# A change to a kernel

A Trainium2 kernel in raw Bass. Each change is traced through the code before it is run; then its result is given, and at the end why.

## The inputs

From the reference program:

~~~python
kernel_name = 'mk_recurrent_d1_jaxref_r2_2a5619'
~~~

The reference program's inputs, by name, type and shape:

~~~text
L0_attn_x: float32 [4, 2048, 512]
L0_attn_W_qkv: float32 [1536, 512]
L0_attn_conv_w: float32 [1536, 1, 4]
L0_attn_W_z: float32 [512, 512]
L0_attn_W_b: float32 [16, 512]
L0_attn_W_a: float32 [16, 512]
L0_attn_dt_bias: float32 [16]
L0_attn_A_log: float32 [16]
L0_attn_W_out: float32 [512, 512]
L0_ffn_W_sw: float32 [512, 8]
L0_ffn_b_sw: float32 [8]
L0_ffn_W1: float32 [8, 512, 2048]
L0_ffn_b1: float32 [8, 2048]
L0_ffn_W2: float32 [8, 2048, 512]
L0_ffn_b2: float32 [8, 512]
~~~

## The kernel

This version passes the check below. Parts that the changes do not touch are left out, as marked.

~~~python
from contextlib import ExitStack
import concourse.bass as bass
from concourse import mybir
from concourse.alu_op_type import AluOpType as ALU
ACT = mybir.ActivationFunctionType
F32 = mybir.dt.float32
F32R = mybir.dt.float32r
BF16 = mybir.dt.bfloat16
I32 = mybir.dt.int32
U32 = mybir.dt.uint32
AX = mybir.AxisListType
P = 128
GELU_R = 2.0 ** 0.5 / 1.41421
STAGES = [
    ("stats", 0), ("heads_tm", 0), ("xn", 0), ("norms", 0), ("rms", "prev"), ("decay_cm", 0), ("tile", 0, 0),
    ("xT", 0), ("oT", "prev"), ("tile", 0, 1), ("gates", 0), ("unit", 0), ("oLo", "prev"), ("tile", 0, 2),
    ("out", "prev"), ("route", 0), ("conv", 0), ("unit", 1), ("tile", 0, 3), ("factor", 0), ("conv", 1),
    ("unit", 2), ("finish", 0), ("softplus", 0), ("conv", 2),
    ("heads_tm", 1), ("norms", 1), ("rms", 0), ("decay_cm", 1), ("tile", 1, 0), ("unit", 3), ("oT", 0),
    ("tile", 1, 1), ("conv", 3), ("oLo", 0), ("unit", 4), ("tile", 1, 2), ("out", 0), ("conv", 4), ("unit", 5),
    ("tile", 1, 3), ("decays", 0), ("unit", 6), ("conv", 5), ("finish", 1), ("unit", 7),
]
NEXT = {"stats", "xn", "xT", "gates", "route", "factor", "softplus", "decays", "unit", "conv"}
FRONT = [s for s in STAGES if s[0] in NEXT]
FIRST = [s for s in STAGES if s[1] != "prev"]
LAST = [s for s in STAGES if s[0] not in NEXT]
TAIL = [s for s in STAGES if s[1] == "prev"]
BANKS = ["pj0", "pj1", "eb", "sc", "o", "kv", "m0", "m1"]
def fills_of(stage):
    kind, c = stage[0], stage[1]
    return {
        "heads_tm": [("m0", f"kT{c}"), ("m1", f"vT{c}"), ("kv", f"ss{c}")],
        "decay_cm": [("eb", f"cd{c}")],
        "tile": [("eb", f"e{stage[1:]}"), ("sc", f"s{stage[1:]}")],
        "xT": [("m0", "x0"), ("m1", "x1")],
        "gates": [("m0", "g")],
        "route": [("m0", "r")],
        "decays": [("m0", "e")],
        "oT": [("m1", f"oT{c}")],
        "out": [("m1", f"out{c}")],
        "unit": [(f"pj{c % 2}", f"u{c}")] if kind == "unit" else [],
        "finish": [("o", f"o{c}"), ("kv", f"kv{c}")],
    }.get(kind, [])
def names_in(stages, bank):
    return [name for st in stages for b, name in fills_of(st) if b == bank]
class Step:
    def __init__(self, n, half, parity, stages, groups):
        self.n, self.half, self.parity, self.stages = n, half, parity, stages
        self.base = {}
# ... lines 50 to 59 left out
    def fill(self, bank, name):
        return self.base[bank] + (names_in(self.stages, bank).index(name) + 1)
    def chunk(self, c):
        return 2 * self.n + (-1 if c == "prev" else c)
def steps_of(eng, groups, body, ahead=0):
    body(Step(-1, -1, 1, FRONT, groups))
    body(Step(0, 0, 0, FIRST, groups))
    pairs = (groups - 2 - ahead) // 2
    with eng.Fori(0, pairs) as i:
        body(Step(2 * i + 1, i, 1, STAGES, groups))
        body(Step(2 * i + 2, i + 1, 0, STAGES, groups))
    for n in range(2 * pairs + 1, groups - 1):
        body(Step(n, n // 2, n % 2, STAGES, groups))
    body(Step(groups - 1, (groups - 1) // 2, 1, LAST, groups))
    body(Step(groups, groups // 2, 0, TAIL, groups))
def after(eng, semaphore, count):
    if not (isinstance(count, int) and count <= 0):
        eng.wait_ge(semaphore, count)
def row(ap, i):
    return ap[i] if isinstance(i, int) else ap[bass.ds(i, 1)].squeeze(0)
def column(ap, i):
    return ap[:, i:i + 1] if isinstance(i, int) else ap[:, bass.ds(i, 1)]
def build(nc, x, W_qkv, conv_w, W_z, W_b, W_a, dt_bias, A_log, W_out, W_sw, b_sw, W1, b1, W2, b2, out):
    xf = x.rearrange("b t d -> (b t) d")
    outf = out.rearrange("b t d -> (b t) d")
    NTOK, D = xf.shape
    xs_tab = nc.dram_tensor("xs_tab", [NTOK, D], F32, kind="Internal").ap()
    s_tab = nc.dram_tensor("s_tab", [NTOK, D], F32, kind="Internal").ap()
    tok_tab = nc.dram_tensor("tok_tab", [NTOK, 1], I32, kind="Internal").ap()
    with ExitStack() as top:
        bank = {b: top.enter_context(nc.psum_tensor(f"bank_{b}", [P, 512], F32)) for b in BANKS}
        ident = top.enter_context(nc.sbuf_tensor("ident", [P, P], F32))
# ... lines 92 to 96 left out
def phase_a(nc, ctx, bank, ident, xf, outf, xs_tab, s_tab, tok_tab, W_qkv, conv_w, W_z, W_b, W_a,
            dt_bias, A_log, W_out, W_sw, b_sw, T):
    NTOK, D = xf.shape
    C3, (H, _), E = W_qkv.shape[0], W_b.shape, W_sw.shape[1]
    HD = D // H
    CAP = NTOK // E
    GT = 2 * P
    GROUPS = NTOK // GT
    PER_BATCH = T // GT
    KC = D // P
    NCT = C3 // P
    QT = D // P
    HPT = P // HD
    NG = E + 2 * H
    WCOLS = C3 + 2 * D
    NU = NCT // 2
    NO_TOKEN = 1 << 20
# ... lines 114 to 116 left out
    def sb(name, shape, dt=F32):
        return ctx.enter_context(nc.sbuf_tensor(name, shape, dt))
    def sem(name):
        return ctx.enter_context(nc.semaphore(name))
# ... lines 121 to 135 left out
    bias_row = sb("bias_row", [P, NG])
    cw = sb("cw", [P, NCT, 4])
    wT_hi = sb("wT_hi", [P, KC, WCOLS], F32R)
    wT_lo = sb("wT_lo", [P, KC, WCOLS], F32R)
    wg = sb("wg", [P, KC, NG])
    wg_hi = sb("wg_hi", [P, KC, NG], F32R)
    wg_lo = sb("wg_lo", [P, KC, NG], F32R)
    no_token = sb("no_token", [P, NTOK // P], I32)
    xin = [sb(f"xin{i}", [P, 2, D]) for i in range(2)]
    xn = sb("xn", [P, 2, D])
    xs = [sb(f"xs{i}", [P, 2, D]) for i in range(2)]
    xT_hi = sb("xT_hi", [P, KC, GT], F32R)
    xT_lo = sb("xT_lo", [P, KC, GT], F32R)
    pre = [sb(f"pre{i}", [P, 2, GT + 3]) for i in range(2)]
    halo = sb("halo", [P, NCT, 3])
    qkv = [sb(f"qkv{i}", [P, NCT, GT]) for i in range(2)]
    sz = [sb(f"sz{i}", [P, 2, D]) for i in range(2)]
    bn = sb("bn", [P, 2, 6])
    mv = sb("mv", [P, 2, 2])
    ln_sd = sb("ln_sd", [P, 2])
    rstd = sb("rstd", [P, 2])
    nmr = sb("nmr", [P, 2])
    gl = sb("gl", [P, 2, NG])
# ... lines 159 to 176 left out
    factor = sb("factor", [P, 2])
# ... lines 178 to 190 left out
    sq = sb("sq", [P, 2 * QT, P])
# ... lines 192 to 206 left out
    o1 = sb("o1", [P, D])
    oz = o1
# ... lines 209 to 219 left out
    filled = {b: sem(f"{b}_filled") for b in BANKS}
    emptied = {b: sem(f"{b}_emptied") for b in BANKS}
    (const_ready, rows_staged, rows_turned, wT_hi_ready, wT_lo_ready, small_loaded, gate_rows_loaded,
     gate_turned, wg_step, negA_ready, tok_cleared, const_made) = (sem(n) for n in (
         "const_ready rows_staged rows_turned wT_hi_ready wT_lo_ready small_loaded gate_rows_loaded "
         "gate_turned wg_step negA_ready tok_cleared const_made").split())
    x_loaded = [sem(f"x_loaded{i}") for i in range(2)]
    xs_stored = [sem(f"xs_stored{i}") for i in range(2)]
    tok_scattered = [sem(f"tok_scattered{i}") for i in range(2)]
    (bn_ready, mv_ready, ln_sd_ready, rstd_ready, nmr_ready, xn_ready, xT_hi_ready, route_step, slot_ready,
     lexp_ready, bexp_ready, yexp_ready, factor_step, xs_ready, tok_step,
     soft_step, e_raw_ready, e_step, eTz_step, halo_in, halo_saved, tap_ready, conv_step, qkv_ready) = (
         sem(n) for n in (
             "bn_ready mv_ready ln_sd_ready rstd_ready nmr_ready xn_ready xT_hi_ready route_step slot_ready "
             "lexp_ready bexp_ready yexp_ready factor_step xs_ready tok_step "
             "soft_step e_raw_ready e_step eTz_step halo_in halo_saved tap_ready conv_step qkv_ready").split())
    (sq_ready, rqk_ready, vscale_ready, qbd_ready, qd_ready, cdlast_ready, wlast_ready, weighed, vw_ready,
# ... lines 237 to 241 left out
    ROWS = [W_qkv[i * P:(i + 1) * P, :] for i in range(NCT)]
    ROWS += [W_z[i * P:(i + 1) * P, :] for i in range(QT)] + [W_out[i * P:(i + 1) * P, :] for i in range(QT)]
    POLY = [0.25 ** k / (2 * k + 1) for k in range(1, 9)]
    ROUTE, FACTOR, SOFT = 13, 5, 9 + len(POLY)
    LOGITS, BCOL, ACOL = slice(0, E), slice(E, E + H), slice(E + H, NG)
    def heads(ap):
        return ap.rearrange("p (h d) -> p h d", d=HD)
# ... lines 249 to 252 left out
        for dst, src in ((bias_row[:, LOGITS], b_sw), (bias_row[:, ACOL], dt_bias), (negA[:, :], A_log)):
# ... lines 254 to 298 left out
    def _(pe):
        def split3(dst, pairs):
            for i, ((ah, al), (bh, bl)) in enumerate(pairs):
                pe.matmul(dst, ah, bh, start=i == 0, stop=False)
                pe.matmul(dst, ah, bl, start=False, stop=False)
                mm = pe.matmul(dst, al, bh, start=False, stop=i == len(pairs) - 1)
            return mm
        def open_bank(g, b, name):
            after(pe, emptied[b], g.fill(b, name) - 1)
# ... lines 308 to 321 left out
        def weigh(g, c, t):
            q = g.chunk(c)
            if t == 0:
                open_bank(g, "o", f"o{c}")
                pe.wait_ge(emptied["m1"], g.fill("m1", f"vT{c}"))
            pe.wait_ge(emptied["sc"], g.fill("sc", f"s{(c, t)}"))
            for h in range(HPT):
                col = slice((t * HPT + h) * HD, (t * HPT + h + 1) * HD)
                mm = pe.matmul(bank["o"][:, col], pm[t % 2][:, h * P:(h + 1) * P], vp[:, col],
                               start=(t == 0 and h == 0), stop=False, skip_group_check=True)
            mm.then_inc(weighed, 1)
        def body(g):
            cur = qkv[g.parity]
            for st in g.stages:
                kind, c = st[0], st[1]
                if kind == "heads_tm":
                    cols = slice(c * P, (c + 1) * P)
                    open_bank(g, "m0", f"kT{c}")
                    pe.wait_ge(qkv_ready, NU * g.n + 4)
                    for k in range(QT):
                        mm = pe.transpose(bank["m0"][:, k * P:(k + 1) * P], cur[:, QT + k, cols], ident[:, :])
                    mm.then_inc(filled["m0"], 1)
                    open_bank(g, "m1", f"vT{c}")
                    pe.wait_ge(qkv_ready, NU * g.n + NU)
                    for k in range(QT):
                        mm = pe.transpose(bank["m1"][:, k * P:(k + 1) * P], cur[:, 2 * QT + k, cols], ident[:, :])
                    mm.then_inc(filled["m1"], 1)
                    open_bank(g, "kv", f"ss{c}")
                    pe.wait_ge(sq_ready, g.chunk(c) + 1)
                    for k in range(2 * QT):
                        mm = pe.matmul(bank["kv"][:, k * HPT:(k + 1) * HPT], sq[:, k, :], headsum[:, :], start=True, stop=True)
                    mm.then_inc(filled["kv"], 1)
                elif kind == "decay_cm":
                    open_bank(g, "eb", f"cd{c}")
                    pe.wait_ge(eTz_step, 2 * (g.n + 1))
                    for k in range(QT):
# ... lines 358 to 385 left out
                elif kind == "xT":
                    pe.wait_ge(xn_ready, 2 * (g.n + 2))
                    for b in range(2):
                        open_bank(g, f"m{b}", f"x{b}")
# ... lines 390 to 393 left out
                elif kind == "gates":
                    open_bank(g, "m0", "g")
                    pe.wait_ge(emptied["m1"], g.fill("m1", "x1"))
                    for t in range(2):
                        dst = bank["m0"][:, t * NG:(t + 1) * NG]
                        tk = slice(t * P, (t + 1) * P)
                        for k in range(KC):
                            for j, (a, w) in enumerate(((xT_hi, wg_hi), (xT_hi, wg_lo), (xT_lo, wg_hi), (xT_lo, wg_lo))):
                                mm = pe.matmul(dst, a[:, k, tk], w[:, k, :], start=(k == 0 and j == 0), stop=(k == KC - 1 and j == 3))
                    mm.then_inc(filled["m0"], 1)
                elif kind == "route":
                    open_bank(g, "m0", "r")
                    pe.wait_ge(route_step, ROUTE * (g.n + 1) + 6)
                    flat = oh[:, :, :].rearrange("p t e -> p (t e)")
                    pe.matmul(bank["m0"][:, 0:2 * E], tri[:, :], flat, start=True, stop=True)
# ... lines 409 to 416 left out
                elif kind == "unit":
                    b = f"pj{c % 2}"
                    open_bank(g, b, f"u{c}")
                    if c < NU:
                        for j in range(2):
                            col = slice((2 * c + j) * P, (2 * c + j + 1) * P)
                            mm = split3(bank[b][:, j * GT:(j + 1) * GT],
                                        [((wT_hi[:, k, col], wT_lo[:, k, col]), (xT_hi[:, k, :], xT_lo[:, k, :])) for k in range(KC)])
                    else:
                        tk = slice((c - NU) * P, (c - NU + 1) * P)
                        mm = split3(bank[b][:, :],
                                    [((xT_hi[:, k, tk], xT_lo[:, k, tk]), (wT_hi[:, k, C3:C3 + D], wT_lo[:, k, C3:C3 + D])) for k in range(KC)])
                    mm.then_inc(filled[b], 1)
                elif kind == "oT":
                    open_bank(g, "m1", f"oT{c}")
                    pe.wait_ge(og_ready, g.chunk(c) + 1)
                    for k in range(KC):
                        mm = pe.transpose(bank["m1"][:, k * P:(k + 1) * P], og[:, k * P:(k + 1) * P], ident[:, :])
                    mm.then_inc(filled["m1"], 1)
                elif kind == "out":
                    open_bank(g, "m1", f"out{c}")
                    split3(bank["m1"][:, :], [((oT_hi[:, k, :], oT_lo[:, k, :]), (wT_hi[:, k, C3 + D:WCOLS], wT_lo[:, k, C3 + D:WCOLS]))
                                              for k in range(KC)]).then_inc(filled["m1"], 1)
        steps_of(pe, GROUPS, body)
    @block.scalar
    def _(act):
# ... lines 443 to 447 left out
        def body(g):
            cur, nxt = qkv[g.parity], 1 - g.parity
            for st in g.stages:
                kind, c = st[0], st[1]
                if kind == "stats":
                    act.wait_ge(mv_ready, 2 * (g.n + 2))
                    act.activation(ln_sd[:, :], mv[:, :, 1], ACT.Sqrt, bias=eps_ln[:, :]).then_inc(ln_sd_ready, 1)
                elif kind == "xn":
                    act.wait_ge(nmr_ready, g.n + 2)
                    after(act, xs_ready, 2 * (g.n + 1))
                    for t in range(2):
                        act.activation(xn[:, t, :], xin[nxt][:, t, :], ACT.Identity, bias=nmr[:, t:t + 1], scale=rstd[:, t:t + 1]).then_inc(xn_ready, 1)
                elif kind == "heads_tm":
                    act.wait_ge(qkv_ready, NU * g.n + 4)
                    act.activation(sq[:, :, :], cur[:, 0:2 * QT, c * P:(c + 1) * P], ACT.Square).then_inc(sq_ready, 1)
                    act.wait_ge(filled["m0"], g.fill("m0", f"kT{c}"))
                    act.copy(k_tm[:, :], bank["m0"][:, :]).then_inc(emptied["m0"], 1)
                elif kind == "norms":
                    act.wait_ge(filled["kv"], g.fill("kv", f"ss{c}"))
                    act.activation(nsd[:, :], bank["kv"][:, 0:2 * H], ACT.Sqrt, bias=eps_n[:, :]).then_inc(emptied["kv"], 1)
                elif kind == "rms":
                    act.wait_ge(ovar_ready, g.chunk(c) + 1)
                    act.activation(osd[:, :], ovar[:, :], ACT.Sqrt, bias=eps_n[:, :], scale=1.0 / HD).then_inc(osd_ready, 1)
                elif kind == "xT":
                    for b in range(2):
                        act.wait_ge(filled[f"m{b}"], g.fill(f"m{b}", f"x{b}"))
                        act.copy(xT_hi[:, 2 * b:2 * b + 2, :], bank[f"m{b}"][:, :].rearrange("p (k t) -> p k t", k=2)).then_inc(xT_hi_ready, 1)
                elif kind == "gates":
                    act.wait_ge(route_step, ROUTE * (g.n + 1) + 7)
                    act.activation(lexp[:, :, :], lsub[:, :, :], ACT.Exp).then_inc(lexp_ready, 1)
                    act.activation(bexp[:, :, :], gl[:, :, BCOL], ACT.Exp, scale=-1.0).then_inc(bexp_ready, 1)
                    act.activation(yexp[:, :, :], aabs[:, :, :], ACT.Exp, scale=-1.0).then_inc(yexp_ready, 1)
                elif kind == "softplus":
                    act.wait_ge(soft_step, SOFT * (g.n + 2))
                    act.activation(e_raw[:, :, :], dec[:, :, :], ACT.Exp).then_inc(e_raw_ready, 1)
                elif kind == "decays":
                    act.wait_ge(filled["m0"], g.fill("m0", "e"))
                    act.copy(eT[nxt][:, :, :], bank["m0"][0:32, 0:2 * P].rearrange("p (t i) -> p t i", t=2)).then_inc(emptied["m0"], 1)
                elif kind == "unit" and c < NU:
                    b, U = f"pj{c % 2}", NU * (g.n + 1) + c
                    act.wait_ge(filled[b], g.fill(b, f"u{c}"))
                    after(act, conv_step, 6 * (U - 1))
                    after(act, halo_saved, U - 1)
                    act.copy(pre[c % 2][:, :, 3:3 + GT], bank[b][:, :].rearrange("p (j t) -> p j t", j=2)).then_inc(emptied[b], 1)
                    act.wait_ge(emptied[b], g.fill(b, f"u{c}"))
                    for j in range(2):
                        act.activation(qkv[nxt][:, 2 * c + j, :], pre[c % 2][:, j, 3:3 + GT], ACT.Copy, scale=cw[:, 2 * c + j, 3:4]).then_inc(tap_ready, 1)
                elif kind == "unit":
                    b = f"pj{c % 2}"
                    act.wait_ge(filled[b], g.fill(b, f"u{c}"))
                    after(act, oz_ready, 2 * g.n)
                    act.activation(sz[nxt][:, c - NU, :], bank[b][:, :], ACT.Silu).then_inc(emptied[b], 1)
                elif kind == "conv":
                    act.wait_ge(conv_step, 6 * (NU * (g.n + 1) + c + 1))
                    v = qkv[nxt][:, 2 * c:2 * c + 2, :]
                    act.activation(v, v, ACT.Silu).then_inc(qkv_ready, 1)
                elif kind == "finish":
                    q = g.chunk(c)
                    act.wait_ge(emptied["o"], g.fill("o", f"o{c}"))
                    after(act, ovar_ready, q)
                    act.activation(osq[:, :], o1[:, :], ACT.Square).then_inc(osq_ready, 1)
                elif kind == "oT":
                    act.wait_ge(filled["m1"], g.fill("m1", f"oT{c}"))
                    act.copy(oT_hi[:, :, :], bank["m1"][:, :].rearrange("p (k t) -> p k t", k=KC)).then_inc(oT_hi_ready, 1)
                elif kind == "out":
                    q = g.chunk(c)
# ... lines 514 to 522 left out
    def _(dve):
        dve.memset(bias_row[:, BCOL], 0.0).then_inc(wg_step, 1)
        for i in range(len(ROWS)):
            dve.wait_ge(wT_hi_ready, i + 1)
            col = slice(i * P, (i + 1) * P)
            dve.tensor_tensor(wT_lo[:, :, col], bank[f"m{i % 2}"][:, :].rearrange("p (k c) -> p k c", k=KC),
                              wT_hi[:, :, col].bitcast(F32), ALU.subtract).then_inc(wT_lo_ready, 1)
        dve.wait_ge(gate_turned, 1)
        dve.tensor_copy(wg[:, :, E:NG], bank["eb"][:, 0:KC * 2 * H].rearrange("p (k h) -> p k h", k=KC)).then_inc(gate_turned, 1)
        dve.wait_ge(gate_turned, 2)
        dve.tensor_copy(wg_hi[:, :, :], wg[:, :, :]).then_inc(wg_step, 1)
        dve.wait_ge(wg_step, 2)
        dve.tensor_tensor(wg_lo[:, :, :], wg[:, :, :], wg_hi[:, :, :].bitcast(F32), ALU.subtract).then_inc(wg_step, 1)
        dve.wait_ge(negA_ready, 1)
        dve.tensor_scalar(negA[:, :], negA[:, :], -1.0, None, ALU.mult).then_inc(negA_ready, 1)
        dve.wait_ge(negA_ready, 2)
        dve.wait_ge(const_ready, 1)
        def body(g):
            cur, nxt = qkv[g.parity], 1 - g.parity
            r0, f0, e0 = ROUTE * (g.n + 1), FACTOR * (g.n + 1), 3 * (g.n + 1)
            for st in g.stages:
                kind, c = st[0], st[1]
                q = g.chunk(c) if c == "prev" or kind not in NEXT else None
                if kind == "stats":
                    dve.wait_ge(x_loaded[nxt], 16 * (g.half + 1 + g.parity))
                    for t in range(2):
                        dve.bn_stats(bn[:, t, :], xin[nxt][:, t, :]).then_inc(bn_ready, 1)
# ... lines 550 to 566 left out
                    dve.tensor_tensor(heads(vp[:, :]), heads(bank["m1"][:, :]), vscale[:, :].unsqueeze(2).to_broadcast([P, H, HD]),
                                      ALU.mult).then_inc(emptied["m1"], 1)
# ... lines 569 to 593 left out
                    dve.tensor_tensor(kvm[:, :, :], bank["kv"][:, :].rearrange("p (t v) -> p t v", t=QT),
                                      bdmask[:, :].unsqueeze(1).to_broadcast([P, QT, P]), ALU.mult).then_inc(emptied["kv"], 1)
# ... lines 596 to 598 left out
                elif kind == "oT":
# ... lines 600 to 602 left out
                    dve.wait_ge(oz_ready, q + 1)
                    dve.tensor_tensor(heads(og[:, :]), heads(oz[:, :]), orn[:, :].unsqueeze(2).to_broadcast([P, H, HD]), ALU.mult).then_inc(og_ready, 1)
                elif kind == "oLo":
                    dve.wait_ge(oT_hi_ready, q + 1)
                    dve.tensor_tensor(oT_lo[:, :, :], bank["m1"][:, :].rearrange("p (k t) -> p k t", k=KC),
                                      oT_hi[:, :, :].bitcast(F32), ALU.subtract).then_inc(emptied["m1"], 1)
                elif kind == "xT":
                    for b in range(2):
                        dve.wait_ge(xT_hi_ready, 2 * (g.n + 1) + b + 1)
                        dve.tensor_tensor(xT_lo[:, 2 * b:2 * b + 2, :], bank[f"m{b}"][:, :].rearrange("p (k t) -> p k t", k=2),
                                          xT_hi[:, 2 * b:2 * b + 2, :].bitcast(F32), ALU.subtract).then_inc(emptied[f"m{b}"], 1)
                elif kind == "gates":
                    dve.wait_ge(filled["m0"], g.fill("m0", "g"))
                    dve.tensor_tensor(gl[:, :, :], bank["m0"][:, 0:2 * NG].rearrange("p (t c) -> p t c", t=2),
                                      bias_row[:, :].unsqueeze(1).to_broadcast([P, 2, NG]), ALU.add).then_inc(emptied["m0"], 1)
                    dve.wait_ge(emptied["m0"], g.fill("m0", "g"))
                    dve.tensor_reduce(mx[:, :], gl[:, :, LOGITS], AX.X, ALU.max).then_inc(route_step, 1)
                    dve.wait_ge(route_step, r0 + 1)
                    mxb = mx[:, :].unsqueeze(2).to_broadcast([P, 2, E])
                    dve.tensor_tensor(lsub[:, :, :], gl[:, :, LOGITS], mxb, ALU.subtract).then_inc(route_step, 1)
                    dve.tensor_tensor(eq[:, :, :], gl[:, :, LOGITS], mxb, ALU.is_equal).then_inc(route_step, 1)
                    dve.wait_ge(route_step, r0 + 3)
                    eb = eidx[:, :].unsqueeze(1).to_broadcast([P, 2, E])
                    dve.tensor_tensor(cand[:, :, :], eq[:, :, :], eb, ALU.mult).then_inc(route_step, 1)
                    dve.wait_ge(route_step, r0 + 4)
                    dve.tensor_reduce(rid[:, :], cand[:, :, :], AX.X, ALU.min).then_inc(route_step, 1)
                    dve.wait_ge(route_step, r0 + 5)
                    dve.tensor_tensor(oh[:, :, :], eb, rid[:, :].unsqueeze(2).to_broadcast([P, 2, E]), ALU.is_equal).then_inc(route_step, 1)
# ... lines 631 to 640 left out
                    dve.tensor_tensor(count[:, :], count[:, :], m0[:, 3 * E:4 * E], ALU.add).then_inc(emptied["m0"], 1)
# ... lines 642 to 663 left out
                    def settled(steps):
                        dve.wait_ge(soft_step, k + steps)
# ... lines 666 to 696 left out
                elif kind == "conv":
                    U = NU * (g.n + 1) + c
# ... lines 699 to 708 left out
    def _(pool):
        made = [0]
        def settle(op):
            made[0] += 1
            op.then_inc(const_made, 1)
            pool.wait_ge(const_made, made[0])
        def select(tile, pattern, op, fill, base=0, mult=1):
            settle(pool.affine_select(out=tile, in_=tile, pattern=pattern, compare_op=op, fill=fill, base=base, channel_multiplier=mult))
# ... lines 717 to 747 left out
        def body(g):
            cur, nxt = qkv[g.parity], 1 - g.parity
            for st in g.stages:
# ... lines 751 to 764 left out
                elif kind == "finish":
                    pool.wait_ge(wlast_ready, 4 * (q + 1))
                    pool.wait_ge(emptied["m1"], g.fill("m1", f"vT{c}"))
                    pool.tensor_tensor(heads(vw[:, :]), heads(vp[:, :]), wlast[:, :].unsqueeze(2).to_broadcast([P, H, HD]), ALU.mult).then_inc(vw_ready, 1)
                    pool.wait_ge(filled["o"], g.fill("o", f"o{c}"))
                    pool.wait_ge(cdlast_ready, q + 1)
                    pool.tensor_tensor(state[:, :, :], state[:, :, :], cdlast[:, :].unsqueeze(2).to_broadcast([P, QT, P]), ALU.mult).then_inc(state_decayed, 1)
                    pool.wait_ge(state_decayed, q + 1)
                    pool.wait_ge(emptied["kv"], g.fill("kv", f"kv{c}"))
                    pool.tensor_tensor(state[:, :, :], state[:, :, :], kvm[:, :, :], ALU.add).then_inc(state_ready, 1)
                    pool.wait_ge(emptied["o"], g.fill("o", f"o{c}"))
                    for i in range(2):
                        pool.wait_ge(emptied[f"pj{i}"], g.base[f"pj{i}"])
                    pool.wait_ge(osq_ready, q + 1)
                    pool.tensor_tensor(oz[:, :], o1[:, :], sz[g.parity][:, c, :], ALU.mult).then_inc(oz_ready, 1)
                elif kind == "out":
                    pool.wait_ge(fd_ready, q + 1)
                    pool.wait_ge(emptied["m1"], g.fill("m1", f"out{c}"))
                    pool.tensor_tensor(ob[:, :], s_sb[:, :], fd[:, :], ALU.mult).then_inc(ob_step, 1)
                    pool.wait_ge(ob_step, q + 1)
                    pool.wait_ge(xr_loaded, 16 * (q + 1))
                    pool.tensor_tensor(ob[:, :], ob[:, :], xr[:, :], ALU.add).then_inc(ob_ready, 1)
                elif kind == "factor":
                    pool.wait_ge(factor_step, FACTOR * (g.n + 2))
                    pool.wait_ge(xn_ready, 2 * (g.n + 2))
                    after(pool, fd_ready, 2 * g.n)
                    after(pool, xs_stored[nxt], 16 * (g.half + g.parity))
# ... lines 792 to 803 left out
                    for t in range(2):
                        pool.indirect_dma_start(
                            out=tok_tab, out_offset=bass.IndirectOffsetOnAxis(ap=slot[nxt][:, t:t + 1].bitcast(U32), axis=0),
                            in_=tok[nxt][:, t:t + 1], in_offset=None, bounds_check=NTOK - 1, oob_is_err=False).then_inc(tok_scattered[nxt], 16)
                elif kind == "decays":
                    pool.wait_ge(emptied["m0"], g.fill("m0", "e"))
                    pool.sem_inc(pool_held, 1)
                    pool.tensor_copy(eTz[nxt][:, :, :], eT[nxt][:, :, :].bitcast(F32)).then_inc(eTz_step, 1)
                    pool.wait_ge(eTz_step, 2 * (g.n + 1) + 1)
                    pool.sem_inc(pool_held, 1)
                    pool.tensor_copy(eTz[nxt][:, :, 0], zeros[0:32, 0:2]).then_inc(eTz_step, 1)
                elif kind == "unit" and c < NU:
                    U = NU * (g.n + 1) + c
                    cols = slice(2 * c, 2 * c + 2)
                    after(pool, conv_step, 6 * (U - 1))
                    after(pool, halo_saved, U)
                    pool.sem_inc(pool_held, 1)
                    pool.tensor_tensor(pre[c % 2][:, :, 0:3], halo[:, cols, :],
                                       column(keep_halo, g.n + 1).unsqueeze(2).to_broadcast([P, 2, 3]), ALU.mult).then_inc(halo_in, 1)
                    pool.wait_ge(halo_in, U + 1)
                    b = f"pj{c % 2}"
# ... lines 825 to 830 left out
def phase_b(nc, ctx, bank, ident, xf, outf, xs_tab, s_tab, tok_tab, W1, b1, W2, b2):
    NTOK, D = xf.shape
    E, _, FF = W1.shape
    KC = D // P
    CAP = NTOK // E
    FT = FF // P
    HS = 512
    PASSES = CAP // HS
    ST = HS // P
    CH = 4
    NCH = FT // CH
    NYB = 4
    TURN = FT // 2
    assert PASSES == 2 and ST == NYB
    def sb(name, shape, dt=F32):
        return ctx.enter_context(nc.sbuf_tensor(name, shape, dt))
    def sem(name):
        return ctx.enter_context(nc.semaphore(name))
# ... lines 849 to 854 left out
    xT_hi = [sb(f"bxT_hi{i}", [P, KC, HS], F32R) for i in range(2)]
    xT_lo = [sb(f"bxT_lo{i}", [P, KC, HS], F32R) for i in range(2)]
# ... lines 857 to 883 left out
    def experts(eng, body):
        body(0, False)
        with eng.Fori(1, E - 1) as e:
            body(e, False)
        body(E - 1, True)
# ... lines 889 to 913 left out
        def body(e, last):
            for a in range(PASSES):
                u = PASSES * e + a
                if not (last and a == PASSES - 1):
                    after(sp, y_scattered, 16 * ST * u)
                    sp.sem_inc(sp_held, 1)
                    sp.dma_start(tok[1 - a][:, :], row(tok_u, u + 1)).then_inc(tok_loaded, 16)
            if not last:
                load(e + 1, False)
# ... lines 923 to 929 left out
        def gather(dst, table, numbers, done):
            pool.sem_inc(pool_held, 1)
            for t in range(ST):
                pool.indirect_dma_start(out=dst[:, t, :], out_offset=None, in_=table,
                                        in_offset=bass.IndirectOffsetOnAxis(ap=numbers[:, t:t + 1].bitcast(U32), axis=0),
                                        bounds_check=NTOK - 1, oob_is_err=False).then_inc(done, 16)
# ... lines 936 to 966 left out
        def turn(u, k):
            if k == 0:
                pe.wait_ge(xs_gathered, 16 * ST * (u + 1))
            after(pe, t_emptied, KC * u + k - 1)
            for t in range(ST):
                mm = pe.transpose(tbank[k % 2][:, t * P:(t + 1) * P], xg[:, t, k * P:(k + 1) * P], ident[:, :])
            mm.then_inc(t_filled, 1)
        def layer1(u, a, f):
            k, i = FT * u + f, f % 2
            pe.wait_ge(w1_lo_ready, k + 1)
            if f == 0:
                pe.wait_ge(t_emptied, KC * (u + 1))
            after(pe, hid_ready, k - 1)
            n = 0
            for c in range(KC):
                for w, xt in ((w1_hi, xT_hi), (w1_hi, xT_lo), (w1_lo, xT_hi)):
                    mm = pe.matmul(hbank[i][:, :], w[i][:, c, :], xt[a][:, c, :], start=(n == 0), stop=(n == 3 * KC - 1))
                    n += 1
            mm.then_inc(h_filled, 1)
        def layer2(u, f):
            k, i = FT * u + f, f % 2
            pe.wait_ge(w2_lo_ready, k + 1)
            pe.wait_ge(hid_lo_ready, k + 1)
            if f == 0:
                after(pe, y_emptied, ST * u)
            for t in range(ST):
                tk = slice(t * P, (t + 1) * P)
                for n, (h, w) in enumerate(((hid_hi, w2_hi), (hid_hi, w2_lo), (hid_lo, w2_hi))):
                    mm = pe.matmul(ybank[t][:, :], h[i][:, tk], w[i][:, :], start=(f == 0 and n == 0), stop=(f == FT - 1 and n == 2))
            mm.then_inc(y_filled, 1)
# ... lines 997 to 999 left out
        def body(e, last):
            for a in range(PASSES):
                u = PASSES * e + a
                final = last and a == PASSES - 1
                for f in range(FT):
                    if TURN <= f < TURN + KC and not final:
                        turn(u + 1, f - TURN)
                    if f < FT - 1:
                        layer1(u, a, f + 1)
                    elif not final:
                        layer1(u + 1, 1 - a, 0)
                    layer2(u, f)
# ... lines 1012 to 1014 left out
        def turned(u, a, k):
            act.wait_ge(t_filled, KC * u + k + 1)
            act.copy(xT_hi[a][:, k, :], tbank[k % 2][:, :]).then_inc(bxT_hi_ready, 1)
        def split_w1(e, a, f):
            if a == 0 and f % CH == 0:
                act.wait_ge(raw_loaded[f // CH % 2], 32 * (NCH // 2 * e + f // CH // 2 + 1))
            act.copy(w1_hi[f % 2][:, :, :], w1_raw[:, :, f * P:(f + 1) * P]).then_inc(w1_hi_ready, 1)
        def split_w2(k, f):
            after(act, y_filled, k - 1)
            act.copy(w2_hi[f % 2][:, :], w2_raw[:, f, :]).then_inc(w2_hi_ready, 1)
        def gate(u, tiles):
            for t in tiles:
                act.wait_ge(y_emptied, ST * u + t + 1)
                act.activation(y[:, t, :], y[:, t, :], ACT.Silu).then_inc(y_gated, 1)
# ... lines 1029 to 1063 left out
        def turned(u, a, k):
            dve.wait_ge(bxT_hi_ready, KC * u + k + 1)
            dve.tensor_tensor(xT_lo[a][:, k, :], tbank[k % 2][:, :], xT_hi[a][:, k, :].bitcast(F32), ALU.subtract).then_inc(t_emptied, 1)
        def split_w1(k, f):
            dve.wait_ge(w1_hi_ready, k + 1)
            dve.tensor_tensor(w1_lo[f % 2][:, :, :], w1_raw[:, :, f * P:(f + 1) * P], w1_hi[f % 2][:, :, :].bitcast(F32), ALU.subtract).then_inc(w1_lo_ready, 1)
        def split_w2(k, f):
            dve.wait_ge(w2_hi_ready, k + 1)
            dve.tensor_tensor(w2_lo[f % 2][:, :], w2_raw[:, f, :], w2_hi[f % 2][:, :].bitcast(F32), ALU.subtract).then_inc(w2_lo_ready, 1)
# ... lines 1073 to 1101 left out
_ARGS = {
# ... lines 1103 to 1106 left out
def kernel(**inputs):
# ... lines 1108 to 1113 left out
    for name, given in _ARGS.items():
        a = _np.ascontiguousarray(inputs[given])
        arrays[f"in_{name}"] = a
        args[name] = nc.dram_tensor(f"in_{name}", a.shape, _mybir.dt.from_np(a.dtype), kind="ExternalInput").ap()
    shape = inputs["L0_attn_x"].shape
    out = nc.dram_tensor("out_0", shape, _mybir.dt.float32, kind="ExternalOutput").ap()
# ... lines 1120 to 1123 left out
~~~

## The check

Each version is built for the chip and then run in the instruction-level simulator with its race detector on. The run must end, and the outputs must be finite and agree with the reference within bounds. A version can fail by a data race, a semaphore race, a deadlock, NaN or inf, wrong values, a read of memory that it has not written, or a refusal by the build. The simulator fills memory that was never written with NaN and refuses most reads of bytes that still belong to an earlier tile.

## Change 1, to the kernel above

~~~diff
--- before.py
+++ after.py
@@ -12,15 +12,19 @@
 P = 128
 GELU_R = 2.0 ** 0.5 / 1.41421
 STAGES = [
-    ("stats", 0), ("heads_tm", 0), ("xn", 0), ("norms", 0), ("rms", "prev"), ("decay_cm", 0), ("tile", 0, 0),
-    ("xT", 0), ("oT", "prev"), ("tile", 0, 1), ("gates", 0), ("unit", 0), ("oLo", "prev"), ("tile", 0, 2),
-    ("out", "prev"), ("route", 0), ("conv", 0), ("unit", 1), ("tile", 0, 3), ("factor", 0), ("conv", 1),
-    ("unit", 2), ("finish", 0), ("softplus", 0), ("conv", 2),
-    ("heads_tm", 1), ("norms", 1), ("rms", 0), ("decay_cm", 1), ("tile", 1, 0), ("unit", 3), ("oT", 0),
-    ("tile", 1, 1), ("conv", 3), ("oLo", 0), ("unit", 4), ("tile", 1, 2), ("out", 0), ("conv", 4), ("unit", 5),
-    ("tile", 1, 3), ("decays", 0), ("unit", 6), ("conv", 5), ("finish", 1), ("unit", 7),
+    ("heads_tm", 0), ("decay_cm", 0), ("z", 0), ("vT", 0), ("norms", 0), ("rms", "prev"), ("stats", 0),
+    ("tile", 0, 0), ("xn", 0), ("z", 1), ("oT", "prev"),
+    ("tile", 0, 1), ("xT", 0), ("oLo", "prev"), ("out", "prev"),
+    ("tile", 0, 2), ("gates", 0), ("unit", 0), ("squares", 1), ("route", 0),
+    ("tile", 0, 3), ("softplus", 0), ("unit", 1), ("factor", 0),
+    ("finish", 0), ("conv", 0), ("unit", 2),
+    ("heads_tm", 1), ("vT", 1), ("decay_cm", 1), ("norms", 1), ("rms", 0), ("silu", 0), ("conv", 1), ("silu", 1), ("unit", 3),
+    ("tile", 1, 0), ("oT", 0), ("conv", 2), ("silu", 2), ("unit", 4),
+    ("tile", 1, 1), ("oLo", 0), ("out", 0), ("conv", 3), ("silu", 3), ("next_squares", 0),
+    ("tile", 1, 2), ("decays", 0), ("unit", 5), ("conv", 4), ("silu", 4),
+    ("tile", 1, 3), ("conv", 5), ("finish", 1), ("silu", 5),
 ]
-NEXT = {"stats", "xn", "xT", "gates", "route", "factor", "softplus", "decays", "unit", "conv"}
+NEXT = {"stats", "xn", "xT", "gates", "route", "factor", "softplus", "decays", "unit", "conv", "silu", "next_squares"}
 FRONT = [s for s in STAGES if s[0] in NEXT]
 FIRST = [s for s in STAGES if s[1] != "prev"]
 LAST = [s for s in STAGES if s[0] not in NEXT]
@@ -29,7 +33,9 @@
 def fills_of(stage):
     kind, c = stage[0], stage[1]
     return {
-        "heads_tm": [("m0", f"kT{c}"), ("m1", f"vT{c}"), ("kv", f"ss{c}")],
+        "heads_tm": [("m0", f"kT{c}"), ("kv", f"ss{c}")],
+        "vT": [("m1", f"vT{c}")],
+        "z": [(f"pj{c}", f"z{c}")] if kind == "z" else [],
         "decay_cm": [("eb", f"cd{c}")],
         "tile": [("eb", f"e{stage[1:]}"), ("sc", f"s{stage[1:]}")],
         "xT": [("m0", "x0"), ("m1", "x1")],
@@ -138,8 +144,7 @@
     wT_hi = sb("wT_hi", [P, KC, WCOLS], F32R)
     wT_lo = sb("wT_lo", [P, KC, WCOLS], F32R)
     wg = sb("wg", [P, KC, NG])
-    wg_hi = sb("wg_hi", [P, KC, NG], F32R)
-    wg_lo = sb("wg_lo", [P, KC, NG], F32R)
+    wg_hl = sb("wg_hl", [P, KC, 2, NG], F32R)
     no_token = sb("no_token", [P, NTOK // P], I32)
     xin = [sb(f"xin{i}", [P, 2, D]) for i in range(2)]
     xn = sb("xn", [P, 2, D])
@@ -149,7 +154,7 @@
     pre = [sb(f"pre{i}", [P, 2, GT + 3]) for i in range(2)]
     halo = sb("halo", [P, NCT, 3])
     qkv = [sb(f"qkv{i}", [P, NCT, GT]) for i in range(2)]
-    sz = [sb(f"sz{i}", [P, 2, D]) for i in range(2)]
+    sz = sb("sz", [P, 2, D])
     bn = sb("bn", [P, 2, 6])
     mv = sb("mv", [P, 2, 2])
     ln_sd = sb("ln_sd", [P, 2])
@@ -226,11 +231,11 @@
     x_loaded = [sem(f"x_loaded{i}") for i in range(2)]
     xs_stored = [sem(f"xs_stored{i}") for i in range(2)]
     tok_scattered = [sem(f"tok_scattered{i}") for i in range(2)]
-    (bn_ready, mv_ready, ln_sd_ready, rstd_ready, nmr_ready, xn_ready, xT_hi_ready, route_step, slot_ready,
+    (bn_ready, mv_ready, ln_sd_ready, rstd_ready, nmr_ready, xn_ready, xT_hi_ready, gl_ready, route_step, slot_ready,
      lexp_ready, bexp_ready, yexp_ready, factor_step, xs_ready, tok_step,
      soft_step, e_raw_ready, e_step, eTz_step, halo_in, halo_saved, tap_ready, conv_step, qkv_ready) = (
          sem(n) for n in (
-             "bn_ready mv_ready ln_sd_ready rstd_ready nmr_ready xn_ready xT_hi_ready route_step slot_ready "
+             "bn_ready mv_ready ln_sd_ready rstd_ready nmr_ready xn_ready xT_hi_ready gl_ready route_step slot_ready "
              "lexp_ready bexp_ready yexp_ready factor_step xs_ready tok_step "
              "soft_step e_raw_ready e_step eTz_step halo_in halo_saved tap_ready conv_step qkv_ready").split())
     (sq_ready, rqk_ready, vscale_ready, qbd_ready, qd_ready, cdlast_ready, wlast_ready, weighed, vw_ready,
@@ -341,16 +346,17 @@
                     for k in range(QT):
                         mm = pe.transpose(bank["m0"][:, k * P:(k + 1) * P], cur[:, QT + k, cols], ident[:, :])
                     mm.then_inc(filled["m0"], 1)
-                    open_bank(g, "m1", f"vT{c}")
-                    pe.wait_ge(qkv_ready, NU * g.n + NU)
-                    for k in range(QT):
-                        mm = pe.transpose(bank["m1"][:, k * P:(k + 1) * P], cur[:, 2 * QT + k, cols], ident[:, :])
-                    mm.then_inc(filled["m1"], 1)
                     open_bank(g, "kv", f"ss{c}")
                     pe.wait_ge(sq_ready, g.chunk(c) + 1)
                     for k in range(2 * QT):
                         mm = pe.matmul(bank["kv"][:, k * HPT:(k + 1) * HPT], sq[:, k, :], headsum[:, :], start=True, stop=True)
                     mm.then_inc(filled["kv"], 1)
+                elif kind == "vT":
+                    open_bank(g, "m1", f"vT{c}")
+                    pe.wait_ge(qkv_ready, NU * g.n + NU)
+                    for k in range(QT):
+                        mm = pe.transpose(bank["m1"][:, k * P:(k + 1) * P], cur[:, 2 * QT + k, c * P:(c + 1) * P], ident[:, :])
+                    mm.then_inc(filled["m1"], 1)
                 elif kind == "decay_cm":
                     open_bank(g, "eb", f"cd{c}")
                     pe.wait_ge(eTz_step, 2 * (g.n + 1))
@@ -395,11 +401,12 @@
                     open_bank(g, "m0", "g")
                     pe.wait_ge(emptied["m1"], g.fill("m1", "x1"))
                     for t in range(2):
-                        dst = bank["m0"][:, t * NG:(t + 1) * NG]
+                        dst = bank["m0"][:, 2 * t * NG:2 * (t + 1) * NG]
                         tk = slice(t * P, (t + 1) * P)
                         for k in range(KC):
-                            for j, (a, w) in enumerate(((xT_hi, wg_hi), (xT_hi, wg_lo), (xT_lo, wg_hi), (xT_lo, wg_lo))):
-                                mm = pe.matmul(dst, a[:, k, tk], w[:, k, :], start=(k == 0 and j == 0), stop=(k == KC - 1 and j == 3))
+                            for j, a in enumerate((xT_hi, xT_lo)):
+                                mm = pe.matmul(dst, a[:, k, tk], wg_hl[:, k, :, :].rearrange("p a c -> p (a c)"),
+                                               start=(k == 0 and j == 0), stop=(k == KC - 1 and j == 1))
                     mm.then_inc(filled["m0"], 1)
                 elif kind == "route":
                     open_bank(g, "m0", "r")
@@ -417,16 +424,17 @@
                 elif kind == "unit":
                     b = f"pj{c % 2}"
                     open_bank(g, b, f"u{c}")
-                    if c < NU:
-                        for j in range(2):
-                            col = slice((2 * c + j) * P, (2 * c + j + 1) * P)
-                            mm = split3(bank[b][:, j * GT:(j + 1) * GT],
-                                        [((wT_hi[:, k, col], wT_lo[:, k, col]), (xT_hi[:, k, :], xT_lo[:, k, :])) for k in range(KC)])
-                    else:
-                        tk = slice((c - NU) * P, (c - NU + 1) * P)
-                        mm = split3(bank[b][:, :],
-                                    [((xT_hi[:, k, tk], xT_lo[:, k, tk]), (wT_hi[:, k, C3:C3 + D], wT_lo[:, k, C3:C3 + D])) for k in range(KC)])
+                    for j in range(2):
+                        col = slice((2 * c + j) * P, (2 * c + j + 1) * P)
+                        mm = split3(bank[b][:, j * GT:(j + 1) * GT],
+                                    [((wT_hi[:, k, col], wT_lo[:, k, col]), (xT_hi[:, k, :], xT_lo[:, k, :])) for k in range(KC)])
                     mm.then_inc(filled[b], 1)
+                elif kind == "z":
+                    b = f"pj{c}"
+                    open_bank(g, b, f"z{c}")
+                    tk = slice(c * P, (c + 1) * P)
+                    split3(bank[b][:, :], [((xT_hi[:, k, tk], xT_lo[:, k, tk]), (wT_hi[:, k, C3:C3 + D], wT_lo[:, k, C3:C3 + D]))
+                                           for k in range(KC)]).then_inc(filled[b], 1)
                 elif kind == "oT":
                     open_bank(g, "m1", f"oT{c}")
                     pe.wait_ge(og_ready, g.chunk(c) + 1)
@@ -457,9 +465,12 @@
                     after(act, xs_ready, 2 * (g.n + 1))
                     for t in range(2):
                         act.activation(xn[:, t, :], xin[nxt][:, t, :], ACT.Identity, bias=nmr[:, t:t + 1], scale=rstd[:, t:t + 1]).then_inc(xn_ready, 1)
+                elif kind in ("squares", "next_squares"):
+                    of = g.n + (kind == "next_squares")
+                    act.wait_ge(qkv_ready, NU * of + 4)
+                    act.activation(sq[:, :, :], qkv[nxt if kind == "next_squares" else g.parity][:, 0:2 * QT, c * P:(c + 1) * P],
+                                   ACT.Square).then_inc(sq_ready, 1)
                 elif kind == "heads_tm":
-                    act.wait_ge(qkv_ready, NU * g.n + 4)
-                    act.activation(sq[:, :, :], cur[:, 0:2 * QT, c * P:(c + 1) * P], ACT.Square).then_inc(sq_ready, 1)
                     act.wait_ge(filled["m0"], g.fill("m0", f"kT{c}"))
                     act.copy(k_tm[:, :], bank["m0"][:, :]).then_inc(emptied["m0"], 1)
                 elif kind == "norms":
@@ -483,7 +494,7 @@
                 elif kind == "decays":
                     act.wait_ge(filled["m0"], g.fill("m0", "e"))
                     act.copy(eT[nxt][:, :, :], bank["m0"][0:32, 0:2 * P].rearrange("p (t i) -> p t i", t=2)).then_inc(emptied["m0"], 1)
-                elif kind == "unit" and c < NU:
+                elif kind == "unit":
                     b, U = f"pj{c % 2}", NU * (g.n + 1) + c
                     act.wait_ge(filled[b], g.fill(b, f"u{c}"))
                     after(act, conv_step, 6 * (U - 1))
@@ -492,12 +503,12 @@
                     act.wait_ge(emptied[b], g.fill(b, f"u{c}"))
                     for j in range(2):
                         act.activation(qkv[nxt][:, 2 * c + j, :], pre[c % 2][:, j, 3:3 + GT], ACT.Copy, scale=cw[:, 2 * c + j, 3:4]).then_inc(tap_ready, 1)
-                elif kind == "unit":
-                    b = f"pj{c % 2}"
-                    act.wait_ge(filled[b], g.fill(b, f"u{c}"))
-                    after(act, oz_ready, 2 * g.n)
-                    act.activation(sz[nxt][:, c - NU, :], bank[b][:, :], ACT.Silu).then_inc(emptied[b], 1)
-                elif kind == "conv":
+                elif kind == "z":
+                    b = f"pj{c}"
+                    act.wait_ge(filled[b], g.fill(b, f"z{c}"))
+                    after(act, oz_ready, 2 * g.n - 1 + c)
+                    act.activation(sz[:, c, :], bank[b][:, :], ACT.Silu).then_inc(emptied[b], 1)
+                elif kind == "silu":
                     act.wait_ge(conv_step, 6 * (NU * (g.n + 1) + c + 1))
                     v = qkv[nxt][:, 2 * c:2 * c + 2, :]
                     act.activation(v, v, ACT.Silu).then_inc(qkv_ready, 1)
@@ -530,9 +541,9 @@
         dve.wait_ge(gate_turned, 1)
         dve.tensor_copy(wg[:, :, E:NG], bank["eb"][:, 0:KC * 2 * H].rearrange("p (k h) -> p k h", k=KC)).then_inc(gate_turned, 1)
         dve.wait_ge(gate_turned, 2)
-        dve.tensor_copy(wg_hi[:, :, :], wg[:, :, :]).then_inc(wg_step, 1)
+        dve.tensor_copy(wg_hl[:, :, 0, :], wg[:, :, :]).then_inc(wg_step, 1)
         dve.wait_ge(wg_step, 2)
-        dve.tensor_tensor(wg_lo[:, :, :], wg[:, :, :], wg_hi[:, :, :].bitcast(F32), ALU.subtract).then_inc(wg_step, 1)
+        dve.tensor_tensor(wg_hl[:, :, 1, :], wg[:, :, :], wg_hl[:, :, 0, :].bitcast(F32), ALU.subtract).then_inc(wg_step, 1)
         dve.wait_ge(negA_ready, 1)
         dve.tensor_scalar(negA[:, :], negA[:, :], -1.0, None, ALU.mult).then_inc(negA_ready, 1)
         dve.wait_ge(negA_ready, 2)
@@ -613,8 +624,10 @@
                                           xT_hi[:, 2 * b:2 * b + 2, :].bitcast(F32), ALU.subtract).then_inc(emptied[f"m{b}"], 1)
                 elif kind == "gates":
                     dve.wait_ge(filled["m0"], g.fill("m0", "g"))
-                    dve.tensor_tensor(gl[:, :, :], bank["m0"][:, 0:2 * NG].rearrange("p (t c) -> p t c", t=2),
-                                      bias_row[:, :].unsqueeze(1).to_broadcast([P, 2, NG]), ALU.add).then_inc(emptied["m0"], 1)
+                    part = bank["m0"][:, 0:4 * NG].rearrange("p (t a c) -> p t a c", t=2, a=2)
+                    dve.tensor_tensor(gl[:, :, :], part[:, :, 0, :], bias_row[:, :].unsqueeze(1).to_broadcast([P, 2, NG]), ALU.add).then_inc(gl_ready, 1)
+                    dve.wait_ge(gl_ready, g.n + 2)
+                    dve.tensor_tensor(gl[:, :, :], gl[:, :, :], part[:, :, 1, :], ALU.add).then_inc(emptied["m0"], 1)
                     dve.wait_ge(emptied["m0"], g.fill("m0", "g"))
                     dve.tensor_reduce(mx[:, :], gl[:, :, LOGITS], AX.X, ALU.max).then_inc(route_step, 1)
                     dve.wait_ge(route_step, r0 + 1)
@@ -773,10 +786,9 @@
                     pool.wait_ge(emptied["kv"], g.fill("kv", f"kv{c}"))
                     pool.tensor_tensor(state[:, :, :], state[:, :, :], kvm[:, :, :], ALU.add).then_inc(state_ready, 1)
                     pool.wait_ge(emptied["o"], g.fill("o", f"o{c}"))
-                    for i in range(2):
-                        pool.wait_ge(emptied[f"pj{i}"], g.base[f"pj{i}"])
+                    pool.wait_ge(emptied[f"pj{c}"], g.fill(f"pj{c}", f"z{c}"))
                     pool.wait_ge(osq_ready, q + 1)
-                    pool.tensor_tensor(oz[:, :], o1[:, :], sz[g.parity][:, c, :], ALU.mult).then_inc(oz_ready, 1)
+                    pool.tensor_tensor(oz[:, :], o1[:, :], sz[:, c, :], ALU.mult).then_inc(oz_ready, 1)
                 elif kind == "out":
                     pool.wait_ge(fd_ready, q + 1)
                     pool.wait_ge(emptied["m1"], g.fill("m1", f"out{c}"))
@@ -812,7 +824,7 @@
                     pool.wait_ge(eTz_step, 2 * (g.n + 1) + 1)
                     pool.sem_inc(pool_held, 1)
                     pool.tensor_copy(eTz[nxt][:, :, 0], zeros[0:32, 0:2]).then_inc(eTz_step, 1)
-                elif kind == "unit" and c < NU:
+                elif kind == "unit":
                     U = NU * (g.n + 1) + c
                     cols = slice(2 * c, 2 * c + 2)
                     after(pool, conv_step, 6 * (U - 1))
~~~

### Trace

1. The hunks, in order.
- `STAGES` is rewritten. "z", "vT", "squares", "silu" and "next_squares" are new, units 6 and 7 go, and `NEXT` gains "silu" and "next_squares".
- `fills_of` moves `vT` into its own stage on m1, and z0/z1 become fills of pj0/pj1.
- `wg_hi`/`wg_lo` become `wg_hl` [P, KC, 2, NG].
- `sz` becomes one buffer instead of two.
- Semaphore `gl_ready` is added.
- PE: a vT branch, gates with the joined operand (two matmuls per k, 2*NG columns per token tile), and a z branch taken out of unit.
- ACT: squares, z with a new `oz_ready` count, and silu taken out of conv.
- DVE: the `wg_hl` setup, and `gl` formed in two adds.
- Pool: finish waits on the z fill and reads the single `sz`.

2. Stage lists. "squares", "z" and "vT" are not in `NEXT`, so they fall in FIRST and LAST and stay out of FRONT. "next_squares" and "silu" fall in FRONT and out of LAST. Step -1 therefore squares chunk 0 of group 0 and step 0 squares chunk 1. `sq_ready` goes 1, 2, and PE waits for `g.chunk(c) + 1`, which is 1, 2. In a middle step n=3 the two counts are 7 and 8, with chunk 0's square made at the end of step 2. The last group's step adds only chunk 1. The counts agree.

3. Can a square overwrite `sq` while PE reads it? ACT's `squares 1` follows `norms 0`, which does `act.wait_ge(filled["kv"], g.fill("kv", f"ss{c}"))`. `next_squares 0` follows `norms 1`, with the same wait for ss1. Its own source wait, `NU * of + 4`, is met by silu 0 to 3, which precede it on ACT. Both directions are closed by those waits.

4. Is `sz` safe as a single buffer? ACT writes `sz[:, c, :]` after `oz_ready` reaches `2 * g.n - 1 + c`. Pool's finish for chunk (n-1, c) raises `oz_ready` to 2(n-1)+c+1 = 2n-1+c, exactly that count. For n=0 the counts are -1 and 0, and `after` skips both. Pool's read waits for `emptied[f"pj{c}"]` at z's fill, which the Silu increments. The ordering holds.

5. Does z read the right xT? In step n it reads group n's `xT_hi`/`xT_lo`, written in step n-1. The overwrite comes from ACT and DVE in this step's xT, after `filled` from PE transposes that follow z in PE order. The Trainium skill states that matmuls start and complete in program order, so those fills imply that z has finished reading.

6. Gates. `wg_hl` halves are written by DVE before use, `wg_step` still counts three, and the PE moving operand is one contiguous run of 2*NG columns per k. The output for t occupies `2 * t * NG : 2 * (t + 1) * NG`. DVE reads `part[:, :, 0, :]`, then waits `gl_ready` for n+2 (1 at step -1, 2 at step 0), then adds `part[:, :, 1, :]`. Each add has one PSUM input, which VectorE allows. `emptied["m0"]` is raised only by the second add. This part holds.

7. Order of the bank fills on pj0: z0, u0, u2, u4; on pj1: z1, u1, u3, u5. PE, ACT and `names_in` use the same stage order. On m0: kT0, x0, g, r, kT1, e, again in stage order.

8. Bank m1 needs the same care, since oT is emptied in a stage other than the one that fills it. The new order around it is `("oT", "prev"), ("tile", 0, 1), ("xT", 0), ("oLo", "prev"), ("out", "prev")`. The m1 fills of a full step start vT0, oTprev, x1, outprev. Question: is oT's content released before x1 must be written?

9. Counts. FRONT fills m1 once (x1). FIRST fills it with vT0, x1, vT1, oT0, out0, so the base at step 1 is 6. In step 1, vT0 = 7, oTprev = 8, x1 = 9. PE at xT, b=1, runs `open_bank(g, f"m{b}", f"x{b}")`, which is `after(pe, emptied[b], g.fill(b, name) - 1)`: `emptied["m1"]` must reach 8.

10. Who raises it to 8? The release of oT is in DVE's oLo: `bank["m1"]... ALU.subtract).then_inc(emptied["m1"], 1)`. ACT's oT copy only increments `oT_hi_ready`. DVE walks `g.stages` in order, so its xT stage comes before that oLo.

11. DVE's xT at b=1 does `dve.wait_ge(xT_hi_ready, 2 * (g.n + 1) + b + 1)`; for n=1 this is 6. ACT gives the sixth increment only after `act.wait_ge(filled["m1"], g.fill("m1", "x1"))`, i.e. 9. PE gives that only after its wait in step 9. The cycle is PE x1, waiting for DVE oLo, behind DVE xT, waiting for ACT xT, waiting for PE x1. All three queues are in order, so nothing passes the blocked instructions.

12. Could another release rescue it? Before oLo of step 1 the m1 increments are x1, then the five of step 0, then vT0's `vp` multiply: 7. Nothing printed adds another, and an extra one would break the count per fill. In the former order xT came ahead of oT, and no m1 fill stood between oT and oLo; now x1 does. For chunk 0's second-half stages, oT 0, then oLo 0, then out 0 have no m1 fill between, so that pair is sound. Steps -1 and 0 lack "prev" stages, so they get past this point; step 1 uses all of `STAGES`.

13. Remaining places. silu c always follows conv c on the list, so its wait for `6 * (NU * (g.n + 1) + c + 1)` has a producer that does not need it first. ACT's unit waits for `conv_step` at `6 * (U - 1)`, two units back, whose conv stands earlier. `__init__` and some DVE and Pool branches are left out, but the waits of the cycle are in the printed lines.

14. Weighing. Steps 2 to 7 close. The m1 cycle of steps 8 to 12 occurs on every schedule in the first full step, whatever the timing. Nothing found in steps -1 or 0 fails sooner. The forecast is a deadlock.

Verdict before the run: it deadlocks (chance of passing: 3 in 100).

### Result

The version deadlocked.

~~~text
DeadlockException: Deadlock detected!
simulate(): machine quiescent with 16 timeline(s) still parked — deadlock:
  Core 0: ACT waits for PE, PE waits for ACT.
  The program has branches, so an instruction said to be still to come may never run.
  Core 0: ACT is stuck at I-2742 (TensorCopy, kernel.py:485): m1_filled (Sem107) is 8 and must be >= 9. PE I-1145 (Matmult, kernel.py:358) adds 1 on each pass of its loop, and PE is stuck in that loop at I-1221; 21 more instructions would add to it.
  Core 0: PE is stuck at I-1221 (Matmult, kernel.py:398): m1_emptied (Sem115) is 7 and must be >= 8. ACT I-2752 (TensorCopy, kernel.py:531) would add 1, but comes 6 ins
~~~

## Trying a fix

Steps 8 to 12 found this fault. In step 9's count, ACT's wait for `m1_filled`, 8 against 9, is x1; PE's wait for `m1_emptied`, 7 against 8, lacks `oLo`'s release. The message is cut. `oLo` must precede `xT`; chunk 0 already has a sound order.

~~~diff
--- before.py
+++ after.py
@@ -15,5 +15,5 @@
     ("heads_tm", 0), ("decay_cm", 0), ("z", 0), ("vT", 0), ("norms", 0), ("rms", "prev"), ("stats", 0),
     ("tile", 0, 0), ("xn", 0), ("z", 1), ("oT", "prev"),
-    ("tile", 0, 1), ("xT", 0), ("oLo", "prev"), ("out", "prev"),
+    ("tile", 0, 1), ("oLo", "prev"), ("xT", 0), ("out", "prev"),
     ("tile", 0, 2), ("gates", 0), ("unit", 0), ("squares", 1), ("route", 0),
     ("tile", 0, 3), ("softplus", 0), ("unit", 1), ("factor", 0),
~~~

DVE now releases oT, raising `emptied["m1"]` to 8, before it waits for x1. That release needs only ACT's oT copy and PE's oT transposes, both earlier than `xT`. No fill moves, so every bank count stays. PE's `out` still waits for x1's release, which now follows `oLo` on DVE. The remaining risk is a second fault later in the first full step, or in a left-out branch, that the deadlock hid. A pass is likely. Chance of passing: 86 in 100.

The patched version passed the check.

The pass confirms that the deadlock is gone; the patched version was not run on a chip. The patch cures the fault, adds no wait and gives up no part of the change. The sentence "`oLo` must precede `xT`" is too strict: an order with `xT` ahead of `oT`, as before the change, also keeps x1 from standing between oT and its release. The forecast's "needs only ACT's oT copy and PE's oT transposes" is too narrow: those transposes wait for `og_ready`, which DVE's oT stage raises.

## Why change 1 failed

The rule is the code's: one release per fill, counted in stage order. What protected these lines before the change was the place of xT ahead of oT, with no m1 fill between oT and oLo. The unmet semaphore waits would hang a chip too (not run); the Trainium skill's page on debugging hangs lists unsatisfiable waits as a cause.

The trace in hindsight. The forecast of a deadlock was right, and steps 8 to 12 decided it.

The trace's cycle passes through DVE, while the message as printed names ACT and PE; the printed oLo and `xT_hi_ready` lines support the DVE link, and the pass after oLo alone was moved bears it out. Step 13 partly rested on the DVE conv branch, which is left out. The patched version keeps the single `sz`, the joined gate operand and the moved squares, so the check accepts them together there.

To carry over. When stages of in-order engines are reordered, list each PSUM bank's fills in the new order and look for a new fill that stands between a fill and the stage that releases it. Where there is one, follow the release to its engine: the order deadlocks if that engine, ahead of the release, waits for the new fill or for work that depends on it.
